# A change to a kernel

A Trainium2 kernel in raw Bass. Each change is traced through the code before it is run; then its result is given, and at the end why.

## The inputs

From the reference program:

~~~python
kernel_name = 'mk_dlrm_tower_d1_rec_r8_637d7f'
~~~

The reference program's inputs, by name, type and shape:

~~~text
dense_ctx: float32 [512, 16]
ids: int32 [512, 27]
tbl_0: float32 [1250, 128]
tbl_1: float32 [1000, 128]
tbl_2: float32 [1000, 128]
tbl_3: float32 [1250, 128]
tbl_4: float32 [12500, 128]
tbl_5: float32 [12500, 128]
tbl_6: float32 [1250, 128]
tbl_7: float32 [125000, 128]
tbl_8: float32 [1000, 128]
tbl_9: float32 [12500, 128]
tbl_10: float32 [1250, 128]
tbl_11: float32 [1250, 128]
tbl_12: float32 [1000, 128]
tbl_13: float32 [1250, 128]
tbl_14: float32 [12500, 128]
tbl_15: float32 [1000, 128]
tbl_16: float32 [12500, 128]
tbl_17: float32 [1000, 128]
tbl_18: float32 [1000, 128]
tbl_19: float32 [1250, 128]
tbl_20: float32 [1250, 128]
tbl_21: float32 [12500, 128]
tbl_22: float32 [1000, 128]
tbl_23: float32 [1000, 128]
tbl_24: float32 [1250, 128]
tbl_25: float32 [1000, 128]
tbl_26: float32 [12500, 128]
W_top1: float32 [367, 512]
b_top1: float32 [512]
W_top2: float32 [512, 256]
b_top2: float32 [256]
W_top3: float32 [256, 1]
~~~

## The kernel

This version passes the check below.

~~~python
from contextlib import ExitStack
import concourse.bass as bass
from concourse import mybir
F32 = mybir.dt.float32
F32R = mybir.dt.float32r
I32 = mybir.dt.int32
ALU = mybir.AluOpType
ACT = mybir.ActivationFunctionType
B, F, D = 512, 27, 128
DENSE, H1, H2 = 16, 512, 256
P = 128
STRIP = 32
BANK = 512
M1, M2 = H1 // P, H2 // P
TILES = [(b, P) for b in range(0, B, P)]
TP = 125
TP_EVEN = TP // 16 * 16
FOUND = [(1, 0, 8), (2, 0, 8), (8, 0, 8), (12, 0, 8), (15, 0, 8), (17, 0, 8), (18, 0, 8), (22, 0, 8), (23, 0,
         8), (25, 0, 8), (0, 128, 10), (3, 128, 10)]
JOBS = [(s0, B - s0) for _, s0, _ in FOUND]
CHUNKS = [c for _, _, c in FOUND]
MOST = max(CHUNKS)
NEEDED = [len([1 for s0, _ in JOBS if s0 <= b0]) for b0, _ in TILES]
MARK_SIZE = 1024
def chunks(n):
    return 1 << (MARK_SIZE // n).bit_length() - 1
UNITS = [(j, c, c + chunks(n)) for j, (_, n) in enumerate(JOBS) for c in range(0, CHUNKS[j], chunks(n))]
def units_of(j):
    return [u for u in UNITS if u[0] == j]
HALF = [units_of(j)[(len(units_of(j)) + 1) // 2][1] for j in range(len(JOBS))]
def chunks_in(j, h):
    return (0, HALF[j]) if h == 0 else (HALF[j], CHUNKS[j])
def units_in(j, h):
    return [u for u in units_of(j) if (u[1] >= HALF[j]) == bool(h)]
BY_ACT = [u for u in UNITS if u[0] >= 1 and u[2] == CHUNKS[u[0]]]
BY_DVE = [u for u in UNITS if u not in BY_ACT]
MB = 8
MARK_BUFS, RAW_BUFS, SPLIT_BUFS, ROW_BUFS = MB, 3, 3, 2
IDS_BANKS, AWAY_BUFS = 3, 2
def through(units, j):
    return len([u for u in units if u[0] <= j])
def lows(j):
    return 2 * j + 1
PLACES = [f for f in range(F) if f not in [x for x, _, _ in FOUND]] + [f for f, _, _ in FOUND[::-1]]
def place_of(j):
    return F - 1 - j
N_GATHERED = [F - n for n in NEEDED]
SLOTS = max(N_GATHERED)
AT_ID = [sum(N_GATHERED[:i]) for i in range(len(TILES))]
PER_BANK = BANK // P
F_PITCH = -(-F // PER_BANK) * PER_BANK
GROUPS = [[range(g, min(g + PER_BANK, ng)) for g in range(0, ng, PER_BANK)] for ng in N_GATHERED]
RING_BANKS = 3
K_STEPS = (F - 1) // 2
PAIRS = F * K_STEPS
BLOCKS = -(-(PAIRS + DENSE) // P)
PAIRS_IN = [min(P, PAIRS - c * P) for c in range(BLOCKS)]
K_IN = [min(P, PAIRS + DENSE - c * P) for c in range(BLOCKS)]
DENSE_AT = PAIRS_IN[-1]
EARLY = P // K_STEPS + 1
MIDDLE = 2 * P // K_STEPS + 1
WARM_FIRST = 5
WARM_SECOND = 0
GRAM_PARTS = 4
ORDER = """
find 0 0, find 0 1, find 1 0, find 1 1, turn 0 0, find 2 0, find 2 1, find 3 0, find 3 1, find 4 0
turn 0 1, find 4 1, turn 0 2, find 5 0, turn 0 3, find 5 1, turn 0 4, find 6 0, find 6 1, find 7 0
find 7 1, turn 1 0, find 8 0, find 8 1, find 9 0, turn 1 1, find 9 1, find 10 0, turn 1 2, turn 1 3
find 10 1, gram 0 0, gram 0 1, gram 0 2, gram 0 3, find 11 0, find 11 1, turn 2 0, pairs 0 0
pairs 0 1, pairs 0 2, turn 2 1, gram 1 0, gram 1 1, gram 1 2, gram 1 3, l1 0 0, l1 0 1, l1 0 2
l1 0 3, l1 0 4, pairs 1 0, pairs 1 1, pairs 1 2, turn 2 2, l2 0 0, l2 0 1, l1 1 0, l1 1 1, l1 1 2
turn 2 3, l1 1 3, l1 1 4, l3 0, gram 2 0, gram 2 1, gram 2 2, gram 2 3, l2 1 0, l2 1 1, turn 3 0
l3 1, pairs 2 0, pairs 2 1, pairs 2 2, l1 2 0, l1 2 1, l1 2 2, turn 3 1, l1 2 3, l1 2 4, turn 3 2
turn 3 3, gram 3 0, gram 3 1, gram 3 2, gram 3 3, l2 2 0, l2 2 1, pairs 3 0, pairs 3 1, pairs 3 2
l3 2, l1 3 0, l1 3 1, l1 3 2, l1 3 3, l1 3 4, l2 3 0, l2 3 1, l3 3
"""
def steps():
    words = [w.split() for w in ORDER.replace("\n", ",").split(",") if w.strip()]
    return [(kind, *(int(n) for n in at)) for kind, *at in words]
STEPS = steps()
PACE = """
8 marks_used 1, 10 marks_used 3, 12 marks_used 6, 14 marks_used 8, 16 marks_used 10, 18 marks_used 13
20 marks_used 15, 22 marks_used 18, 24 marks_used 20, 26 turned 4, 28 marks_used 25, 30 marks_used 27
32 marks_used 30, 34 turned 6, 36 marks_used 35, 38 products 1, 42 products 2
"""
def paces():
    rows = [w.split() for w in PACE.replace("\n", ",").split(",") if w.strip()]
    return {int(gather): (of, int(value)) for gather, of, value in rows}
def takes(step):
    kind, i, *part = step
    if kind == "find":
        return [(kind, i)] if part[0] == 0 else []
    if kind in ("l1", "l2"):
        return [(kind, i, m) for m in range(M1 if kind == "l1" else M2)] if part[0] == 0 else []
    return [] if kind == "gram" else [step]
RING = [use for s in STEPS for use in takes(s)]
MOVED = [s for s in STEPS if s[0] == "turn" or s[0] == "find" and s[2] == 1]
TURNS = [s for s in STEPS if s[0] == "turn"]
def in_ring(moved):
    return RING.index(moved[:2] if moved[0] == "find" else moved)
LAST_OF = [max(e for e, s in enumerate(MOVED)
               if (s[1] <= i if s[0] == "turn" else JOBS[s[1]][0] <= TILES[i][0])) for i in range(len(TILES))]
FIRST_RING = max(in_ring(s) for s in MOVED[:LAST_OF[0] + 1]) + 1
LAST_OF[0] = max(e for e, s in enumerate(MOVED) if in_ring(s) < FIRST_RING)
LATE_RING = len([use for s in STEPS[:STEPS.index(("find", len(JOBS) - 1, 1))] for use in takes(s)])
def ring_at(use):
    e = RING.index(use)
    if e >= LATE_RING:
        at = (e - LATE_RING) % (IDS_BANKS + RING_BANKS)
        return RING_BANKS + 2 + at if at < IDS_BANKS else at - IDS_BANKS
    return e % (RING_BANKS + 2 if e < FIRST_RING else RING_BANKS)
def marks_order():
    made, used, before = 0, 0, []
    for s in STEPS:
        n = min(len(UNITS), used + MARK_BUFS)
        before.append(UNITS[made:n])
        made = max(made, n)
        if s[0] == "find":
            used += len(units_in(s[1], s[2]))
    return before
def build(nc, ids, found_ids, tables, w1, w2, small, denseT, out):
    ctx = ExitStack()
    with ctx:
        def sb(name, shape, dt=F32):
            return ctx.enter_context(nc.sbuf_tensor(name, shape, dt))
        def pb(name, shape):
            return ctx.enter_context(nc.psum_tensor(name, shape, F32))
        def sem(name):
            return ctx.enter_context(nc.semaphore(name))
        ids_sb = sb("ids_sb", [P, sum(N_GATHERED)], I32)
        rows = sb("rows", [P, ROW_BUFS, SLOTS, D])
        rowsT = sb("rowsT", [P, B, F_PITCH])
        rowsT_f = rowsT[:, :, :].rearrange("p b f -> p f b")
        raw = sb("raw", [TP, RAW_BUFS, MOST * D])
        high = sb("high", [TP, SPLIT_BUFS, MOST * D], F32R)
        low = sb("low", [TP, SPLIT_BUFS, MOST * D], F32R)
        fids = sb("fids", [len(FOUND), B], I32)
        fids_r = sb("fids_r", [P, B], F32R)
        pick = sb("pick", [P, len(FOUND), P], F32R)
        row_no_i = {c: sb(f"row_no_i{c}", [P, c], I32) for c in sorted(set(CHUNKS))}
        row_no = {c: sb(f"row_no{c}", [P, c]) for c in sorted(set(CHUNKS))}
        away = sb("away", [TP, AWAY_BUFS, MARK_SIZE])
        marks = sb("marks", [TP, MARK_BUFS, MARK_SIZE], F32R)
        gram = sb("gram", [P, F + K_STEPS, STRIP])
        pairs = sb("pairs", [P, F, K_STEPS])
        pairs_flat = pairs[:, :, :].rearrange("p a k -> p (a k)")
        zT = sb("zT", [P, BLOCKS, B])
        w1_sb = sb("w1_sb", [P, BLOCKS, H1])
        w2_sb = sb("w2_sb", [P, M1, H2])
        small_sb = sb("small_sb", [P, M1 + M2 + M2])
        b1_sb, b2_sb, w3_sb = small_sb[:, 0:M1], small_sb[:, M1:M1 + M2], small_sb[:, M1 + M2:]
        h1T = sb("h1T", [P, M1, P])
        h2T = sb("h2T", [P, M2, P])
        y_sb = sb("y_sb", [1, B])
        ident = sb("ident", [P, P])
        still = sb("still", [P, P])
        ring = pb("ring", [P, RING_BANKS, BANK])
        ids_ps = pb("ids_ps", [P, IDS_BANKS, BANK])
        gram_ps = pb("gram_ps", [P, STRIP, STRIP])
        ids_in = sem("ids_in")
        fids_in = sem("fids_in")
        first_half_in = [sem(f"first_half_in{h}") for h in range(2)]
        raw_in = [sem(f"raw_in{r}") for r in range(RAW_BUFS)]
        w1_in = sem("w1_in")
        w2_in = sem("w2_in")
        small_in = sem("small_in")
        dense_in = sem("dense_in")
        still_ready = sem("still_ready")
        ident_zero = sem("ident_zero")
        ident_ready = sem("ident_ready")
        row_no_made = sem("row_no_made")
        row_no_ready = sem("row_no_ready")
        gram_cleared = sem("gram_cleared")
        pick_ready = sem("pick_ready")
        fids_cleared = sem("fids_cleared")
        fids_ready = sem("fids_ready")
        row_in = [[sem(f"row_in{r}_{s}") for s in range(SLOTS)] for r in range(ROW_BUFS)]
        high_ready = sem("high_ready")
        low_ready = sem("low_ready")
        spread = sem("spread")
        first_marked = sem("first_marked")
        marked = sem("marked")
        marked_too = sem("marked_too")
        away_ready = sem("away_ready")
        marks_used = sem("marks_used")
        turned = sem("turned")
        taken = sem("taken")
        products = sem("products")
        gram_part = sem("gram_part")
        regrouped = sem("regrouped")
        repeated = sem("repeated")
        early_ready = sem("early_ready")
        middle_ready = sem("middle_ready")
        late_ready = sem("late_ready")
        paired = sem("paired")
        z_ready = sem("z_ready")
        z_ready_too = sem("z_ready_too")
        l1_done = sem("l1_done")
        h1_ready = sem("h1_ready")
        l2_done = sem("l2_done")
        h2_ready = sem("h2_ready")
        h2_ready_too = sem("h2_ready_too")
        l3_done = sem("l3_done")
        y_ready = sem("y_ready")
        out_done = sem("out_done")
        def ring_bank(use):
            at = ring_at(use)
            if at < RING_BANKS:
                return ring[:, at, :]
            if at >= RING_BANKS + 2:
                return ids_ps[:, at - RING_BANKS - 2, :]
            at = (at - RING_BANKS) * STRIP // 2
            return gram_ps[:, at:at + STRIP // 2, :].rearrange("p g j -> p (g j)")
        def mark_of(unit, c):
            n = JOBS[unit[0]][1]
            return marks[:, UNITS.index(unit) % MARK_BUFS, (c - unit[1]) * n:(c - unit[1] + 1) * n]
        def marks_of(unit):
            j, c0, c1 = unit
            return marks[:, UNITS.index(unit) % MARK_BUFS, 0:(c1 - c0) * JOBS[j][1]].rearrange(
                "p (c b) -> p c b", c=c1 - c0)
        def window(n, a0, a1):
            flat = gram[0:n, :, :].rearrange("p j i -> p (j i)")
            start = flat[:, (a0 + 1) * STRIP + a0:]
            return bass.AP(start.tensor, start.offset,
                           [list(start.ap[0]), [STRIP + 1, a1 - a0], [STRIP, K_STEPS]])
        block = ctx.enter_context(nc.Block())
        @block.sync
        def _(sp):
            sp.dma_start(ids_sb[:, :], ids).then_inc(ids_in, 16)
            for k, (f, _, c) in enumerate(FOUND):
                if k >= RAW_BUFS:
                    sp.wait_ge(low_ready, lows(k - RAW_BUFS))
                    if k == RAW_BUFS:
                        sp.wait_ge(marks_used, len(units_in(0, 0)))
                whole = tables[f].rearrange("(p r) d -> p (r d)", r=c)
                if k == 0:
                    for h in range(2):
                        d0, d1 = (x * D for x in chunks_in(k, h))
                        for p0, p1 in ((0, TP_EVEN), (TP_EVEN, TP)):
                            sp.dma_start(raw[p0:p1, k, d0:d1], whole[p0:p1, d0:d1]).then_inc(first_half_in[h], 16)
                else:
                    for p0, p1 in ((0, TP_EVEN), (TP_EVEN, TP)):
                        sp.dma_start(raw[p0:p1, k % RAW_BUFS, 0:c * D],
                                     whole[p0:p1, :]).then_inc(raw_in[k % RAW_BUFS], 16)
                if k == 1:
                    sp.dma_start(small_sb[:, :], small).then_inc(small_in, 16)
                if k == 4:
                    sp.dma_start(zT[DENSE_AT:DENSE_AT + DENSE, BLOCKS - 1, :], denseT).then_inc(dense_in, 16)
                if 4 <= k < 4 + BLOCKS:
                    c = k - 4
                    whole_16 = K_IN[c] // 16 * 16
                    for p0, p1 in ((0, whole_16), (whole_16, K_IN[c])):
                        if p1 > p0:
                            sp.dma_start(w1_sb[p0:p1, c, :], w1[c * P + p0:c * P + p1, :]).then_inc(w1_in, 16)
                if k == 4 + BLOCKS:
                    sp.dma_start(w2_sb[:, :, :], w2.rearrange("(m p) n -> p m n", p=P)).then_inc(w2_in, 16)
            sp.wait_ge(y_ready, len(TILES))
            sp.dma_start(out, y_sb[:, :]).then_inc(out_done, 16)
            sp.wait_ge(out_done, 16)
        @block.gpsimd
        def _(pool):
            nc.gpsimd.memset(still[:, :], 0.0).then_inc(still_ready, 1)
            nc.gpsimd.memset(ident[:, :], 0.0).then_inc(ident_zero, 1)
            pool.wait_ge(ident_zero, 1)
            nc.gpsimd.affine_select(out=ident[:, :], in_=ident[:, :], compare_op=ALU.not_equal, fill=1.0,
                                    base=0, pattern=[[-1, P]], channel_multiplier=1).then_inc(ident_ready, 1)
            for c in row_no_i:
                nc.gpsimd.iota(row_no_i[c][:, :], pattern=[[1, c]], base=0,
                               channel_multiplier=c).then_inc(row_no_made, 1)
            for i, (_, n) in enumerate(TILES):
                if i == 0:
                    pool.wait_ge(ids_in, 16)
                for s in range(N_GATHERED[i]):
                    if i >= ROW_BUFS and s % PER_BANK == 0:
                        pool.wait_ge(turned, TURNS.index(("turn", i - ROW_BUFS, s // PER_BANK)) + 1)
                    of, value = paces().get(AT_ID[i] + s, ("", 0))
                    if of == "marks_used":
                        pool.wait_ge(marks_used, value)
                    if of == "turned":
                        pool.wait_ge(turned, value)
                    if of == "l1_done":
                        pool.wait_ge(l1_done, value)
                    if of == "paired":
                        pool.wait_ge(paired, value)
                    if of == "gram_part":
                        pool.wait_ge(gram_part, value)
                    if of == "products":
                        pool.wait_ge(products, value)
                    nc.gpsimd.indirect_dma_start(
                        out=rows[0:n, i % ROW_BUFS, s, :], out_offset=None, in_=tables[PLACES[s]],
                        in_offset=bass.IndirectOffsetOnAxis(ap=ids_sb[0:n, AT_ID[i] + s:AT_ID[i] + s + 1], axis=0),
                    ).then_inc(row_in[i % ROW_BUFS][s], 16)
        @block.tensor
        def _(pe):
            def use_ring(use):
                at = RING.index(use)
                held = [x for x in RING[:at] if ring_at(x) == ring_at(use)]
                if held:
                    kind, i, *part = held[-1]
                    if kind == "pairs":
                        wait_z(i, part[0])
                    elif kind == "l1":
                        pe.wait_ge(h1_ready, M1 * i + part[0] + 1)
                    elif kind == "l2":
                        wait_h2(i, part[0])
                    elif kind == "l3":
                        pe.wait_ge(y_ready, i + 1)
                    else:
                        pe.wait_ge(taken, MOVED.index(("find", i, 1) if kind == "find" else held[-1]) + 1)
                return ring_bank(use)
            def wait_z(i, c):
                if c == 1:
                    pe.wait_ge(z_ready_too, i + 1)
                else:
                    pe.wait_ge(z_ready, 2 * i + c // 2 + 1)
            def wait_h2(i, m):
                pe.wait_ge(h2_ready_too if m else h2_ready, i + 1)
            def spread_ids(j):
                b0, n = JOBS[j]
                if j >= IDS_BANKS:
                    pe.wait_ge(marked, through(BY_DVE, j - IDS_BANKS))
                if j - IDS_BANKS >= 1:
                    pe.wait_ge(away_ready, j - IDS_BANKS)
                if j == IDS_BANKS:
                    pe.wait_ge(pick_ready, 2)
                nc.tensor.matmul(ids_ps[:, j % IDS_BANKS, 0:n], pick[:, j, :], fids_r[:, b0:b0 + n],
                                 start=True, stop=True).then_inc(spread, 1)
            def warm(times, bank):
                for _ in range(times):
                    nc.tensor.matmul(bank[:, 0:P], still[:, :], still[:, :], start=True, stop=True)
            pe.wait_ge(still_ready, 1)
            warm(WARM_FIRST, ring[:, 0, :])
            pe.wait_ge(fids_ready, 1)
            pe.wait_ge(pick_ready, 1)
            for j in range(IDS_BANKS):
                spread_ids(j)
            warm(WARM_SECOND, ring[:, 0, :])
            pe.wait_ge(ident_ready, 1)
            pe.wait_ge(gram_cleared, 1)
            for step in STEPS:
                kind, i = step[:2]
                if kind == "find":
                    _, n = JOBS[i]
                    half = step[2]
                    bank = use_ring(("find", i)) if half == 0 else ring_bank(("find", i))
                    if (i, half) == (0, 0):
                        pe.wait_ge(first_half_in[0], 32)
                    else:
                        pe.wait_ge(low_ready, lows(i) - 1 + half)
                    for unit in units_in(i, half):
                        _, c0, c1 = unit
                        if c1 == CHUNKS[i] and i + IDS_BANKS < len(JOBS):
                            spread_ids(i + IDS_BANKS)
                        if unit in BY_ACT:
                            pe.wait_ge(marked_too, BY_ACT.index(unit) + 1)
                        elif unit == UNITS[0]:
                            pe.wait_ge(first_marked, 1)
                        else:
                            pe.wait_ge(marked, BY_DVE.index(unit) + 1)
                        for c in range(c0, c1):
                            if unit == UNITS[0] and c == c0 + 1:
                                pe.wait_ge(marked, 1)
                            if (i, half) == (0, 0):
                                last = nc.tensor.matmul(bank[:, 0:n], raw[:, 0, c * D:(c + 1) * D],
                                                        mark_of(unit, c).bitcast(F32), start=c == 0, stop=False)
                                continue
                            for part in (high, low):
                                last = nc.tensor.matmul(
                                    bank[:, 0:n], part[:, i % SPLIT_BUFS, c * D:(c + 1) * D], mark_of(unit, c),
                                    start=c == 0 and part is high, stop=c == CHUNKS[i] - 1 and part is low)
                        last.then_inc(marks_used, 1)
                elif kind == "turn":
                    n = TILES[i][1]
                    bank = use_ring(step)
                    for m, s in enumerate(GROUPS[i][step[2]]):
                        pe.wait_ge(row_in[i % ROW_BUFS][s], 16 * (i // ROW_BUFS + 1))
                        last = nc.tensor.transpose(bank[:, m * n:(m + 1) * n],
                                                   rows[0:n, i % ROW_BUFS, s, :], ident[0:n, 0:n])
                    last.then_inc(turned, 1)
                elif kind == "gram":
                    b0, n = TILES[i]
                    part = step[2]
                    if part == 0:
                        pe.wait_ge(taken, LAST_OF[i] + 1)
                        if i >= 1:
                            pe.wait_ge(regrouped, 2 * i)
                    for g in range(part * STRIP // GRAM_PARTS, (part + 1) * STRIP // GRAM_PARTS):
                        for s in range(n // STRIP):
                            places = rowsT[:, b0 + s * STRIP + g, 0:F]
                            last = nc.tensor.matmul(gram_ps[s * STRIP:s * STRIP + F, g, 0:F], places, places,
                                                    start=True, stop=True)
                    last.then_inc(products if part == GRAM_PARTS - 1 else gram_part, 1)
                elif kind == "pairs":
                    n = TILES[i][1]
                    bank = use_ring(step)
                    c = step[2]
                    if c == 0:
                        pe.wait_ge(early_ready, i + 1)
                    elif c == 1:
                        pe.wait_ge(middle_ready, i + 1)
                    else:
                        pe.wait_ge(late_ready, i + 1)
                    nc.tensor.transpose(bank[0:PAIRS_IN[c], 0:n], pairs_flat[0:n, c * P:c * P + PAIRS_IN[c]],
                                        ident[0:n, 0:n]).then_inc(paired, 1)
                elif kind == "l1":
                    b0, n = TILES[i]
                    part = step[2]
                    if part == 0:
                        if i == 0:
                            pe.wait_ge(w1_in, 16 * (BLOCKS + 1))
                            pe.wait_ge(dense_in, 16)
                        banks = [use_ring(use) for use in takes(step)]
                        wait_z(i, 0)
                        for m in range(M1):
                            nc.tensor.matmul(banks[m][:, 0:n], w1_sb[0:K_IN[0], 0, m * P:(m + 1) * P],
                                             zT[0:K_IN[0], 0, b0:b0 + n], start=True, stop=False)
                    else:
                        m = part - 1
                        for c in range(1, BLOCKS):
                            if m == 0:
                                wait_z(i, c)
                            last = nc.tensor.matmul(ring_bank(("l1", i, m))[:, 0:n],
                                                    w1_sb[0:K_IN[c], c, m * P:(m + 1) * P],
                                                    zT[0:K_IN[c], c, b0:b0 + n],
                                                    start=False, stop=c == BLOCKS - 1)
                        last.then_inc(l1_done, 1)
                elif kind == "l2":
                    n = TILES[i][1]
                    half = step[2]
                    if i == 0 and half == 0:
                        pe.wait_ge(w2_in, 16)
                    if half == 0:
                        banks = [use_ring(use) for use in takes(step)]
                    else:
                        banks = [ring_bank(("l2", i, m)) for m in range(M2)]
                    for c in range(half * M1 // 2, (half + 1) * M1 // 2):
                        pe.wait_ge(h1_ready, M1 * i + c + 1)
                        for m in range(M2):
                            last = nc.tensor.matmul(banks[m][:, 0:n], w2_sb[:, c, m * P:(m + 1) * P],
                                                    h1T[:, c, 0:n], start=c == 0, stop=c == M1 - 1)
                            if c == M1 - 1:
                                last.then_inc(l2_done, 1)
                elif kind == "l3":
                    n = TILES[i][1]
                    bank = use_ring(step)
                    for c in range(M2):
                        wait_h2(i, c)
                        last = nc.tensor.matmul(bank[0:1, 0:n], w3_sb[:, c:c + 1], h2T[:, c, 0:n],
                                                start=c == 0, stop=c == M2 - 1)
                    last.then_inc(l3_done, 1)
        @block.vector
        def _(dve):
            def pick_for(j0, j1):
                nc.vector.tensor_copy(pick[:, j0:j1, :], ident[:, j0:j1].rearrange("p (k o) -> p k o", o=1)
                                      .to_broadcast([P, j1 - j0, P])).then_inc(pick_ready, 1)
            nc.vector.memset(gram_ps[:, :, :], 0.0).then_inc(gram_cleared, 1)
            nc.vector.memset(fids_r[:, :].bitcast(F32), 0.0).then_inc(fids_cleared, 1)
            dve.wait_ge(ident_ready, 1)
            pick_for(0, IDS_BANKS)
            dve.wait_ge(fids_cleared, 1)
            dve.wait_ge(fids_in, 16)
            nc.vector.tensor_copy(fids_r[0:len(FOUND), :], fids[:, :]).then_inc(fids_ready, 1)
            dve.wait_ge(row_no_made, len(row_no))
            for c in row_no:
                nc.vector.tensor_copy(row_no[c][:, :], row_no_i[c][:, :]).then_inc(row_no_ready, 1)
            dve.wait_ge(row_no_ready, len(row_no))
            def subtract(j, h):
                dve.wait_ge(high_ready, j + 1)
                d0, d1 = (x * D for x in chunks_in(j, h))
                nc.vector.tensor_tensor(low[:, j % SPLIT_BUFS, d0:d1], raw[:, j % RAW_BUFS, d0:d1],
                                        high[:, j % SPLIT_BUFS, d0:d1].bitcast(F32),
                                        ALU.subtract).then_inc(low_ready, 1)
            def mark(unit):
                j, c0, c1 = unit
                n = JOBS[j][1]
                u = UNITS.index(unit)
                if c0 == 0:
                    dve.wait_ge(spread, j + 1)
                    if j >= 1:
                        dve.wait_ge(away_ready, j)
                if u >= MARK_BUFS:
                    dve.wait_ge(marks_used, u - MARK_BUFS + 1)
                if u == 0:
                    nc.vector.tensor_tensor(mark_of(unit, 0), ids_ps[0:TP, 0, 0:n],
                                            row_no[CHUNKS[j]][0:TP, 0:1].to_broadcast([TP, n]),
                                            ALU.is_equal).then_inc(first_marked, 1)
                    c0 = 1
                which = row_no[CHUNKS[j]][0:TP, c0:c1].rearrange("p (c o) -> p c o", o=1)
                index = ids_ps[0:TP, j % IDS_BANKS, 0:n].rearrange("p (o b) -> p o b", o=1)
                nc.vector.tensor_tensor(marks_of(unit)[:, c0 - c1:, :], index.to_broadcast([TP, c1 - c0, n]),
                                        which.to_broadcast([TP, c1 - c0, n]), ALU.is_equal).then_inc(marked, 1)
                if c0 in (0, HALF[j]) and (j, c0) != (0, 0):
                    subtract(j, int(c0 != 0))
                if u == 1:
                    pick_for(IDS_BANKS, len(FOUND))
            for step, units in zip(STEPS, marks_order()):
                kind, i, *more = step
                for unit in units:
                    if unit in BY_DVE:
                        mark(unit)
                if kind == "gram" and more[0] == GRAM_PARTS - 1:
                    n = TILES[i][1]
                    dve.wait_ge(products, i + 1)
                    if i >= 1:
                        dve.wait_ge(late_ready, i)
                        dve.wait_ge(paired, BLOCKS * i)
                    for j0, j1 in ((0, K_STEPS), (K_STEPS, F)):
                        nc.vector.transpose(gram[0:n, j0:j1, :], gram_ps[0:n, :, j0:j1].rearrange("p s j -> p j s"),
                                            ).then_inc(regrouped, 1)
                    dve.wait_ge(regrouped, 2 * i + 2)
                    nc.vector.tensor_copy(pairs[0:n, 0:EARLY, :], window(n, 0, EARLY)).then_inc(early_ready, 1)
                    dve.wait_ge(repeated, i + 1)
                    nc.vector.tensor_copy(pairs[0:n, EARLY:MIDDLE, :],
                                          window(n, EARLY, MIDDLE)).then_inc(middle_ready, 1)
                elif kind == "pairs":
                    b0, n = TILES[i]
                    c = more[0]
                    if c != 1:
                        dve.wait_ge(paired, BLOCKS * i + c + 1)
                        nc.vector.tensor_copy(zT[0:PAIRS_IN[c], c, b0:b0 + n],
                                              ring_bank(step)[0:PAIRS_IN[c], 0:n]).then_inc(z_ready, 1)
                elif kind == "l2" and more[0] == 1:
                    n = TILES[i][1]
                    if i == 0:
                        dve.wait_ge(small_in, 16)
                    dve.wait_ge(l2_done, M2 * i + 2)
                    nc.vector.tensor_scalar(h2T[:, 1, 0:n], ring_bank(("l2", i, 1))[:, 0:n], b2_sb[:, 1:2], 0.0,
                                            ALU.add, ALU.max).then_inc(h2_ready_too, 1)
        @block.scalar
        def _(act):
            nc.scalar.dma_start(fids[:, :], found_ids).then_inc(fids_in, 16)
            act.wait_ge(ident_ready, 1)
            nc.scalar.activation(h2T[:, 0, 0:1], ident[:, 0:1], ACT.Abs)
            def split(k):
                if k >= RAW_BUFS:
                    act.wait_ge(raw_in[k % RAW_BUFS], 32 * (k // RAW_BUFS + (k % RAW_BUFS > 0)))
                else:
                    act.wait_ge(raw_in[k], 32)
                if k >= SPLIT_BUFS:
                    act.wait_ge(marks_used, through(UNITS, k - SPLIT_BUFS))
                nc.scalar.copy(high[:, k % SPLIT_BUFS, 0:CHUNKS[k] * D],
                               raw[:, k % RAW_BUFS, 0:CHUNKS[k] * D]).then_inc(high_ready, 1)
            def distances(unit):
                j, c0, c1 = unit
                n = JOBS[j][1]
                if j == 1:
                    act.wait_ge(row_no_ready, len(row_no))
                act.wait_ge(spread, j + 1)
                if j - AWAY_BUFS >= 1:
                    act.wait_ge(marked_too, j - AWAY_BUFS)
                for c in range(c0, c1):
                    last = nc.scalar.activation(away[:, j % AWAY_BUFS, (c - c0) * n:(c - c0 + 1) * n],
                                                ids_ps[0:TP, j % IDS_BANKS, 0:n],
                                                ACT.Abs, bias=row_no[CHUNKS[j]][0:TP, c:c + 1], scale=-1.0)
                last.then_inc(away_ready, 1)
            def mark(unit):
                j, c0, c1 = unit
                n = JOBS[j][1]
                u = UNITS.index(unit)
                act.wait_ge(away_ready, j)
                if u >= MARK_BUFS:
                    act.wait_ge(marks_used, u - MARK_BUFS + 1)
                nc.scalar.activation(marks[:, u % MARK_BUFS, 0:(c1 - c0) * n],
                                     away[:, j % AWAY_BUFS, 0:(c1 - c0) * n], ACT.Relu, bias=1.0, scale=-1.0).then_inc(marked_too, 1)
            distances(BY_ACT[0])
            act.wait_ge(first_half_in[1], 32)
            nc.scalar.copy(high[:, 0, HALF[0] * D:CHUNKS[0] * D],
                           raw[:, 0, HALF[0] * D:CHUNKS[0] * D]).then_inc(high_ready, 1)
            mark(BY_ACT[0])
            distances(BY_ACT[1])
            turns = 0
            for step, units in zip(STEPS, marks_order()):
                kind, i = step[:2]
                for unit in units:
                    if unit[1] == 0 and unit[0] + 1 < SPLIT_BUFS:
                        split(unit[0] + 1)
                if kind == "find" and step[2] == 1:
                    b0, n = JOBS[i]
                    if i + 3 < len(JOBS):
                        distances(BY_ACT[i + 2])
                    act.wait_ge(marks_used, through(UNITS, i))
                    nc.scalar.copy(rowsT_f[:, place_of(i), b0:b0 + n],
                                   ring_bank(("find", i))[:, 0:n]).then_inc(taken, 1)
                    if i + 2 < len(JOBS):
                        mark(BY_ACT[i + 1])
                    if i + SPLIT_BUFS < len(JOBS):
                        split(i + SPLIT_BUFS)
                elif kind == "turn":
                    b0, n = TILES[i]
                    group = GROUPS[i][step[2]]
                    turns += 1
                    act.wait_ge(turned, turns)
                    src = ring_bank(step)[:, 0:len(group) * n]
                    nc.scalar.copy(rowsT[:, b0:b0 + n, group[0]:group[-1] + 1],
                                   src.rearrange("p (f b) -> p b f", b=n)).then_inc(taken, 1)
                elif kind == "gram" and step[2] == GRAM_PARTS - 1:
                    n = TILES[i][1]
                    act.wait_ge(regrouped, 2 * i + 1)
                    nc.scalar.copy(gram[0:n, F:F + K_STEPS, K_STEPS:F],
                                   gram[0:n, 0:K_STEPS, K_STEPS:F]).then_inc(repeated, 1)
                    act.wait_ge(repeated, i + 1)
                    act.wait_ge(regrouped, 2 * i + 2)
                    nc.scalar.copy(pairs[0:n, MIDDLE:F, :], window(n, MIDDLE, F)).then_inc(late_ready, 1)
                elif kind == "pairs" and step[2] == 1:
                    b0, n = TILES[i]
                    act.wait_ge(paired, BLOCKS * i + 2)
                    nc.scalar.copy(zT[0:PAIRS_IN[1], 1, b0:b0 + n],
                                   ring_bank(step)[0:PAIRS_IN[1], 0:n]).then_inc(z_ready_too, 1)
                elif kind == "l1" and step[2] > 0:
                    n = TILES[i][1]
                    m = step[2] - 1
                    if i == 0 and m == 0:
                        act.wait_ge(small_in, 16)
                    act.wait_ge(l1_done, M1 * i + m + 1)
                    nc.scalar.activation(h1T[:, m, 0:n], ring_bank(("l1", i, m))[:, 0:n], ACT.Relu,
                                         bias=b1_sb[:, m:m + 1]).then_inc(h1_ready, 1)
                elif kind == "l2" and step[2] == 1:
                    n = TILES[i][1]
                    act.wait_ge(l2_done, M2 * i + 1)
                    nc.scalar.activation(h2T[:, 0, 0:n], ring_bank(("l2", i, 0))[:, 0:n], ACT.Relu,
                                         bias=b2_sb[:, 0:1]).then_inc(h2_ready, 1)
                elif kind == "l3":
                    b0, n = TILES[i]
                    act.wait_ge(l3_done, i + 1)
                    nc.scalar.copy(y_sb[0:1, b0:b0 + n], ring_bank(step)[0:1, 0:n]).then_inc(y_ready, 1)
def kernel(**inputs):
    import concourse.bacc as bacc
    import numpy as np
    from concourse.bass_utils import run_bass_kernel_spmd
    order = []
    for a in range(F):
        for k in range(1, K_STEPS + 1):
            low, high = sorted((PLACES[a], PLACES[(a + k) % F]))
            order.append(high * (high - 1) // 2 + low)
    order += range(PAIRS, PAIRS + DENSE)
    ids = np.asarray(inputs["ids"])
    w1 = np.asarray(inputs["W_top1"])
    b1, b2, w3 = (np.asarray(inputs[n]) for n in ("b_top1", "b_top2", "W_top3"))
    arrays = {
        "ids": np.concatenate([ids[b0:b0 + n, PLACES[:ng]] for (b0, n), ng in zip(TILES, N_GATHERED)], axis=1),
        "found_ids": np.ascontiguousarray(ids[:, [f for f, _, _ in FOUND]].T),
        **{f"tbl_{f}": np.asarray(inputs[f"tbl_{f}"]) for f in range(F)},
        "w1": np.ascontiguousarray(w1[order]),
        "w2": np.asarray(inputs["W_top2"]),
        "small": np.concatenate([x.reshape(-1, P).T for x in (b1, b2, w3)], axis=1),
        "denseT": np.ascontiguousarray(np.asarray(inputs["dense_ctx"]).T),
    }
    nc = bacc.Bacc("TRN2", target_bir_lowering=False, num_devices=1)
    at = {n: nc.dram_tensor(n, a.shape, mybir.dt.from_np(a.dtype), kind="ExternalInput").ap()
          for n, a in arrays.items()}
    out = nc.dram_tensor("y", (1, B), F32, kind="ExternalOutput").ap()
    build(nc, at["ids"], at["found_ids"], [at[f"tbl_{f}"] for f in range(F)],
          at["w1"], at["w2"], at["small"], at["denseT"], out)
    result = run_bass_kernel_spmd(nc, [arrays], core_ids=[0])
    return result.results[0]["y"].reshape(B, 1)
~~~

## The check

Each version is built for the chip and then run in the instruction-level simulator with its race detector on. The run must end, and the outputs must be finite and agree with the reference within bounds. A version can fail by a data race, a semaphore race, a deadlock, NaN or inf, wrong values, a read of memory that it has not written, or a refusal by the build. The simulator fills memory that was never written with NaN and refuses most reads of bytes that still belong to an earlier tile.

## Change 1, to the kernel above

~~~diff
--- before.py
+++ after.py
@@ -16,7 +16,7 @@
 TP = 125
 TP_EVEN = TP // 16 * 16
 FOUND = [(1, 0, 8), (2, 0, 8), (8, 0, 8), (12, 0, 8), (15, 0, 8), (17, 0, 8), (18, 0, 8), (22, 0, 8), (23, 0,
-         8), (25, 0, 8), (0, 128, 10), (3, 128, 10)]
+         8), (25, 0, 8), (0, 128, 10), (3, 128, 10), (6, 256, 10)]
 JOBS = [(s0, B - s0) for _, s0, _ in FOUND]
 CHUNKS = [c for _, _, c in FOUND]
 MOST = max(CHUNKS)
@@ -24,7 +24,7 @@
 MARK_SIZE = 1024
 def chunks(n):
     return 1 << (MARK_SIZE // n).bit_length() - 1
-UNITS = [(j, c, c + chunks(n)) for j, (_, n) in enumerate(JOBS) for c in range(0, CHUNKS[j], chunks(n))]
+UNITS = [(j, c, min(c + chunks(n), CHUNKS[j])) for j, (_, n) in enumerate(JOBS) for c in range(0, CHUNKS[j], chunks(n))]
 def units_of(j):
     return [u for u in UNITS if u[0] == j]
 HALF = [units_of(j)[(len(units_of(j)) + 1) // 2][1] for j in range(len(JOBS))]
@@ -67,12 +67,12 @@
 turn 0 1, find 4 1, turn 0 2, find 5 0, turn 0 3, find 5 1, turn 0 4, find 6 0, find 6 1, find 7 0
 find 7 1, turn 1 0, find 8 0, find 8 1, find 9 0, turn 1 1, find 9 1, find 10 0, turn 1 2, turn 1 3
 find 10 1, gram 0 0, gram 0 1, gram 0 2, gram 0 3, find 11 0, find 11 1, turn 2 0, pairs 0 0
-pairs 0 1, pairs 0 2, turn 2 1, gram 1 0, gram 1 1, gram 1 2, gram 1 3, l1 0 0, l1 0 1, l1 0 2
-l1 0 3, l1 0 4, pairs 1 0, pairs 1 1, pairs 1 2, turn 2 2, l2 0 0, l2 0 1, l1 1 0, l1 1 1, l1 1 2
-turn 2 3, l1 1 3, l1 1 4, l3 0, gram 2 0, gram 2 1, gram 2 2, gram 2 3, l2 1 0, l2 1 1, turn 3 0
-l3 1, pairs 2 0, pairs 2 1, pairs 2 2, l1 2 0, l1 2 1, l1 2 2, turn 3 1, l1 2 3, l1 2 4, turn 3 2
-turn 3 3, gram 3 0, gram 3 1, gram 3 2, gram 3 3, l2 2 0, l2 2 1, pairs 3 0, pairs 3 1, pairs 3 2
-l3 2, l1 3 0, l1 3 1, l1 3 2, l1 3 3, l1 3 4, l2 3 0, l2 3 1, l3 3
+pairs 0 1, pairs 0 2, turn 2 1, gram 1 0, gram 1 1, gram 1 2, gram 1 3, find 12 0, find 12 1, l1 0 0
+l1 0 1, l1 0 2, l1 0 3, l1 0 4, pairs 1 0, pairs 1 1, pairs 1 2, turn 2 2, l2 0 0, l2 0 1, l1 1 0
+l1 1 1, l1 1 2, turn 2 3, l1 1 3, l1 1 4, l3 0, gram 2 0, gram 2 1, gram 2 2, gram 2 3, l2 1 0
+l2 1 1, turn 3 0, l3 1, pairs 2 0, pairs 2 1, pairs 2 2, l1 2 0, l1 2 1, l1 2 2, turn 3 1, l1 2 3
+l1 2 4, turn 3 2, turn 3 3, gram 3 0, gram 3 1, gram 3 2, gram 3 3, l2 2 0, l2 2 1, pairs 3 0
+pairs 3 1, pairs 3 2, l3 2, l1 3 0, l1 3 1, l1 3 2, l1 3 3, l1 3 4, l2 3 0, l2 3 1, l3 3
 """
 def steps():
     words = [w.split() for w in ORDER.replace("\n", ",").split(",") if w.strip()]
@@ -81,7 +81,7 @@
 PACE = """
 8 marks_used 1, 10 marks_used 3, 12 marks_used 6, 14 marks_used 8, 16 marks_used 10, 18 marks_used 13
 20 marks_used 15, 22 marks_used 18, 24 marks_used 20, 26 turned 4, 28 marks_used 25, 30 marks_used 27
-32 marks_used 30, 34 turned 6, 36 marks_used 35, 38 products 1, 42 products 2
+32 marks_used 30, 34 turned 6, 36 marks_used 35, 38 products 1, 42 products 2, 52 products 3
 """
 def paces():
     rows = [w.split() for w in PACE.replace("\n", ",").split(",") if w.strip()]
~~~

### Trace

1. The hunks, in order.
 - `FOUND` gains `(6, 256, 10)`: job 12. Touched: `fids`, `fids_r`, `pick`, `JOBS`, `NEEDED`, `PLACES`, `N_GATHERED`, `AT_ID`, `ids_sb`, `raw`/`high`/`low` slot 0 and `ids_ps` bank 0.
 - `UNITS` clips a unit's end with `min(..., CHUNKS[j])`. Touched: `HALF`, `BY_ACT`, `BY_DVE` and the slots of `marks`.
 - `ORDER` puts `find 12 0, find 12 1` after `gram 1 3`. Touched: `RING`, `MOVED`, `LAST_OF`, `LATE_RING`.
 - `PACE` adds `52 products 3`, one wait on the gpsimd queue.

2. Gather tables. `NEEDED` is now 10, 12, 13, 13, so `N_GATHERED` is 17, 15, 14, 14 and `AT_ID` is 0, 17, 32, 46. `PLACES` has 14 ungathered-by-find tables, then 6, 3, 0 at places 14, 15, 16. `place_of(12)` = 14. Tiles 0 and 1 gather place 14 (17 and 15 slots); tiles 2 and 3 gather 0..13, and job 12 fills place 14 for columns 256:512. The last group of tiles 2 and 3 is `range(12, 14)`, so its copy writes places 12 and 13 only. The places are covered. Table 6 has 125*10 rows (`tbl_6: float32 [1250, 128]`).

3. Space and shapes. `pick` grows by 512 bytes per partition and `ids_sb` shrinks by 8. The big tensors: `rowsT` 57344, `raw`+`high`+`low` 46080, `marks` 32768, `rows` 17408, `away` 8192, `pick` 6656, and about 33600 for the rest: near 202000 bytes. The Trainium skill's SBUF page gives about 208 KiB usable (212992), so about 10 KB stays free. `fids_r[0:13]` and `pick[:, 3:13, :]` fit their tensors.

4. Units. For n = 512, `chunks` gives 2, so jobs 0 to 9 have 4 units each (0..39). For n = 384 it gives 2: jobs 10 and 11 have 5 each (40..49). For n = 256, 1024//256 = 4, so job 12 has (12,0,4), (12,4,8) and (12,8,10): units 50, 51, 52. Would the short last unit break `BY_ACT`? `u[2] == CHUNKS[u[0]]` is 10 == 10 after the clip, so unit 52 is in `BY_ACT`, entry 11. Units 50 and 51 are in `BY_DVE`. Mark slots are 2, 3, 4, each at most 1024 wide.

5. `HALF[12]`: three units, (3 + 1)//2 = 2, so `units_of(12)[2][1]` = 8. For jobs of 4 units the index is 2, chunk 4, unit (j,4,6); for jobs of 5 the index is 3, chunk 6, unit (j,6,8). In both older shapes the unit that starts at `HALF` is a DVE unit, since the ACT unit is one later. For job 12 the unit that starts at `HALF` is (12,8,10), the ACT unit itself. Does any code depend on that?

6. The subtraction is issued only inside the vector queue's `mark`: `if c0 in (0, HALF[j]) and (j, c0) != (0, 0):` then `subtract(j, int(c0 != 0))`. The caller filters: `if unit in BY_DVE: mark(unit)`.
 - Job 0: unit (0,4,6) gives one increment of `low_ready`, the second half only.
 - Job 1: (1,0,2) and (1,4,6) give two; the total is 3 = `lows(1)`.
 - Job 11: (11,0,2) and (11,6,8) give two; the total is 23 = `lows(11)`.
 - Job 12: (12,0,4) has c0 = 0 and gives `subtract(12, 0)` over chunks 0..7, total 24. (12,4,8) has c0 = 4, not in (0, 8), and gives none. (12,8,10) never enters the vector `mark`.
 The scalar queue's own `mark` issues an ACT Relu into `marks` and increments `marked_too`; it holds no subtract. So `subtract(12, 1)` is never issued, and `low_ready` ends at 24.

7. Who waits for 25? In the tensor queue, `pe.wait_ge(low_ready, lows(i) - 1 + half)`: for find 12 0 it is 25 - 1 + 0 = 24, met. For find 12 1 it is 25 - 1 + 1 = 25. `low_ready` is incremented only in `subtract`, by 1, so 25 is never reached. PE stops before unit 52, so `marks_used` stays at 52.

8. Does the rest reach that point, so that this is the first failure? `spread_ids(12)` is issued in find 9 1, after `marked` covers job 9 and `away_ready` is 9, so bank 0 has no reader left. ACT at find 9 1 issues `distances(BY_ACT[11])` with `spread` 13 and `marked_too` 10 (job 10's mark came at find 8 1). `split(12)` waits for `raw_in[0]` 32*4 = 128: the loads k = 3, 6, 9, 12 give exactly 128. SP's load for k = 12 waits for `lows(9)` = 19, which DVE reaches. `marks_used` through job 9 is 40, also reached. The operands are the same kinds on the same engines.

9. Mark pacing. After find 10 0, used = 43, so unit 50 is emitted before `turn 1 2`, waiting for `marks_used` 43: those three units of job 10 are used in find 10 0, ahead on PE. Units 51 and 52 follow once used = 45. ACT's `mark(BY_ACT[11])` is issued at find 10 1. No cycle there.

10. Ring. `LATE_RING` now counts the uses before find 12 1, so pairs 0 and `turn 2 1` stay on the three banks. find 12's bank was last held by `pairs 0 1`, three uses earlier; `use_ring` waits on `z_ready_too` 1, issued by ACT at that earlier step. The l1 uses that go into `ids_ps` come after find 12, by which time PE would have waited for every mark. `LAST_OF[1]` still ends at find 11, so gram 1 does not need find 12.

11. `52 products 3` is tile 3, slot 6. gram 2 needs gathers up to 45 only, so gather 52 does not feed its own wait. Gathers 38 and 42 wait for gram 0 and gram 1, which need turns 2 0 and 2 1 at most (gathers to 39). This closes in the normal order; after the stop at find 12 1, pool also stalls at 52.

12. Who else is held by the stop: ACT at find 12 1 waits for `marks_used` at 53, after 52 were posted. DVE passes gram 1, then stops at later `paired` counts that PE never posts. SP waits for `y_ready` 4. No other queue can supply the missing increment, so the stall holds on every schedule.

13. Ranking: the missing `subtract(12, 1)` is certain and leaves PE at `low_ready` >= 25 with 24 posted. The steps before it show no race or refusal that precedes it, and stale `low` bytes are never read because the wait blocks. The forecast is a hang.

Verdict before the run: it deadlocks (chance of passing: 3 in 100).

### Result

The version deadlocked.

~~~text
DeadlockException: Deadlock detected!
simulate(): machine quiescent with 8 timeline(s) still parked — deadlock:
  Core 0: PE is stuck at I-1022 (EventSemaphore, just before kernel.py:368): low_ready (Sem155) is 24 and must be >= 25. Everything found on this core that adds to it has run; DVE I-1672 (TensorTensor, kernel.py:470) is the last in program order.
  Core 0: ACT is stuck at I-1916 (TensorCopy, kernel.py:582): marks_used (Sem161) is 52 and must be >= 53. PE I-1026 (Matmult, kernel.py:368) would add 1, but comes 4 instructions after I-1022, where PE is stuck.
  Core 0: DVE is stuck at I-1696 (TensorCopy, kernel.py:520): paired (Sem171) is 3 and must be >= 4. PE I-1047 (Matmult, kernel.py:403) would add 1, but comes 20 instructions after I-1022, where PE is stuck; 8 more instructions would add to it.
  Core 0: SP is stuck at I-100 (DMACopy, kernel.py:258): y_ready (Sem180) is 0 and must be >= 4. ACT I-1943 (TensorCopy, kernel.py:625) would add 1, but comes 14 instructions after I-1916, where ACT is stuck; 3 more instructions would add to it.
  Core 0: PL is stuck at I-294 (RegisterMove, just before kernel.py:289): products (Sem164) is 2 and must be >= 3. PE I-1236 (Matmult, kernel.py:390) would add 1, but comes 188 instructions after I-1022, where PE is stuck; 1 more instruction would add to it.
~~~

## Trying a fix

Step 6 found this fault and step 7 its waiter. The message's PE stop, `low_ready` 24 against 25, is the missing `subtract(12, 1)`. `HALF` has to begin at a DVE unit; capping its index before the ACT unit fixes that and leaves jobs 0 to 11 unchanged.

~~~diff
--- before.py
+++ after.py
@@ -28,5 +28,5 @@
 def units_of(j):
     return [u for u in UNITS if u[0] == j]
-HALF = [units_of(j)[(len(units_of(j)) + 1) // 2][1] for j in range(len(JOBS))]
+HALF = [units_of(j)[min((len(units_of(j)) + 1) // 2, len(units_of(j)) - 2)][1] for j in range(len(JOBS))]
 def chunks_in(j, h):
     return (0, HALF[j]) if h == 0 else (HALF[j], CHUNKS[j])
~~~

Four units still give index 2 and five give 3; three now give 1, so `HALF[12]` is 4. Unit 51 then issues `subtract(12, 1)` over chunks 4 to 9 and `low_ready` reaches 25. Find 12 0 uses unit 50; find 12 1 uses 51 and 52, giving `marks_used` 53. No buffer grows. What remains is any fault in the ring after find 12 that the stop had hidden; the counts there close when followed in order. Chance of passing: 91 in 100.

The patched version passed the check.

The run confirms that the capped index restores the missing increment and that no later wait, race or value check fails; the patched version was not run on a chip. The patch cures the fault and keeps the whole change; job 12 is now halved as 4 and 6 chunks. "`HALF` has to begin at a DVE unit" is too strict: the vector queue could issue `subtract(12, 1)` outside `mark`, with `HALF[12]` left at 8.

## Why change 1 failed

The rule comes from the code: `mark` on the vector queue is the only caller of `subtract`, and it runs only for units in `BY_DVE`. With that code left as it is, the unit that starts at `HALF` must be a vector unit, or the second half gets no subtraction.

In the first kernel every job has 4 or 5 units, so `HALF` starts a unit one before the last, a DVE unit for every job.

A chip would hang too (not run): no instruction supplies the increment, and the Trainium skill's page on debugging hangs lists unsatisfiable semaphore waits as a cause.

The trace in hindsight. The forecast was right, and steps 5, 6 and 7 decided it; they hold. The message also bears out the gpsimd stall that step 11 foresaw, and step 12's "later `paired` counts" proved to be 3 of 4. The patched version keeps that job and passes, which agrees with what steps 3 and 10 found on space and the ring.

To carry over. When a new job changes how many units a job has, recompute which engine owns the unit at the half boundary, and count whether every increment issued as a side effect of that unit is still issued.
